# Loading the block start offsets for the edge DMAs four at a time in the sorted path's degree stage

A Trainium2 kernel in Tile, reviewed for correctness before it was run.

## The reference

~~~python
import numpy as np
import jax
import jax.numpy as jnp
def _softmax(x, axis=-1):
    return jax.nn.softmax(x, axis=axis)
def _gelu(x):
    return jax.nn.gelu(x, approximate=True)
def _silu(x):
    return jax.nn.silu(x)
def _sigmoid(x):
    return jax.nn.sigmoid(x)
def _layernorm(x, axis=-1, eps=1e-05):
    m = jnp.mean(x, axis=axis, keepdims=True)
    v = jnp.var(x, axis=axis, keepdims=True)
    return (x - m) / jnp.sqrt(v + eps)
def _scatter_add(tgt, idx, src, axis=0):
    return tgt.at[idx].add(src)
def _segment_sum(src, seg, n):
    return jax.ops.segment_sum(src, seg, n)
kernel_name = 'mk_gnn_resnorm_d1_gnn_r16_9d0d69'
def setup_inputs(seed: int=0):
    np.random.seed(seed)
    _w = jnp.asarray
    def _rec_inputs():
        import jax
        import jax.numpy as jnp
        _gk = jax.random.key(seed)
        x = -0.0003713 + 1 * jax.random.normal(jax.random.fold_in(_gk, 1), (6250, 256), jnp.float32)
        src = jax.random.randint(jax.random.fold_in(_gk, 2), (100000,), 0, 6250, jnp.int32)
        dst = jax.random.randint(jax.random.fold_in(_gk, 3), (100000,), 0, 6250, jnp.int32)
        _o = jnp.argsort(dst, stable=True)
        src = src[_o]
        dst = dst[_o]
        return (x, src, dst)
    x, src, dst = _rec_inputs()
    def _L0_gnn_setup():
        import jax, jax.numpy as jnp
        import numpy as np
        N_NODES = 3125
        def _gcn_layer(h_in, W, b, src, dst, norm_edge, n_nodes):
            h = h_in @ W
            msg = h[src] * norm_edge[:, None]
            agg = jax.ops.segment_sum(msg, dst, num_segments=n_nodes)
            return agg + b
        key = jax.random.key(seed)
        ks = jax.random.split(key, 8)
        n, c_in, c_out = (N_NODES, 256, 256)
        hid = 2 * c_out
        E = 50000
        x = jax.random.normal(ks[0], (n, c_in), dtype=jnp.float32)
        edge_index = jax.random.randint(ks[1], (2, E), 0, n, dtype=jnp.int64)
        def glorot(k, fan_in, fan_out):
            s = jnp.sqrt(6.0 / (fan_in + fan_out)).astype(jnp.float32)
            return jax.random.uniform(k, (fan_in, fan_out), jnp.float32, -s, s)
        return {'x': x, 'edge_index': edge_index, 'W1': glorot(ks[2], c_in, hid), 'b1': jnp.zeros((hid,), jnp.float32), 'W2': glorot(ks[3], hid, hid), 'b2': jnp.zeros((hid,), jnp.float32), 'W3': glorot(ks[4], hid, c_out), 'b3': jnp.zeros((c_out,), jnp.float32)}
    _L0_gnn_all = _L0_gnn_setup()
    _L0_gnn_in = {k: v for k, v in _L0_gnn_all.items() if k in ('W1', 'b1', 'W2', 'b2', 'W3', 'b3')}
    del _L0_gnn_all
    return {'x': x, 'src': src, 'dst': dst, 'L0_gnn_W1': _L0_gnn_in['W1'], 'L0_gnn_b1': _L0_gnn_in['b1'], 'L0_gnn_W2': _L0_gnn_in['W2'], 'L0_gnn_b2': _L0_gnn_in['b2'], 'L0_gnn_W3': _L0_gnn_in['W3'], 'L0_gnn_b3': _L0_gnn_in['b3']}
def reference(x, src, dst, L0_gnn_W1, L0_gnn_b1, L0_gnn_W2, L0_gnn_b2, L0_gnn_W3, L0_gnn_b3):
    import jax
    import jax.numpy as jnp
    def _L0_gnn_ref(x, edge_index, W1, b1, W2, b2, W3, b3):
        import jax, jax.numpy as jnp
        import numpy as np
        N_NODES = 3125
        def _gcn_layer(h_in, W, b, src, dst, norm_edge, n_nodes):
            h = h_in @ W
            msg = h[src] * norm_edge[:, None]
            agg = jax.ops.segment_sum(msg, dst, num_segments=n_nodes)
            return agg + b
        n = x.shape[0]
        loops = jnp.arange(n, dtype=edge_index.dtype)
        src = jnp.concatenate([edge_index[0], loops])
        dst = jnp.concatenate([edge_index[1], loops])
        deg = jax.ops.segment_sum(jnp.ones_like(dst, dtype=x.dtype), dst, num_segments=n)
        dinv = jnp.where(deg > 0, jax.lax.rsqrt(deg), 0.0)
        norm_edge = dinv[src] * dinv[dst]
        h = x
        for W, b in ((W1, b1), (W2, b2), (W3, b3)):
            h = jax.nn.relu(_gcn_layer(h, W, b, src, dst, norm_edge, n))
        return h
    edge_index = jnp.stack([src, dst])
    x = _layernorm(x + _L0_gnn_ref(x, edge_index, L0_gnn_W1, L0_gnn_b1, L0_gnn_W2, L0_gnn_b2, L0_gnn_W3, L0_gnn_b3), axis=-1)
    return x
_drawn_inputs = setup_inputs
def setup_inputs(seed=0):
    import zlib
    import numpy as np
    out = dict(_drawn_inputs(seed))
    spreads = {'L0_gnn_b1': (0.0, 0.267), 'L0_gnn_b2': (0.0, 0.1), 'L0_gnn_b3': (0.0, 0.1)}
    factors = {'L0_gnn_W1': 8.0}
    for name, (base, spread) in spreads.items():
        noise = np.random.default_rng([zlib.crc32(name.encode()), seed]).standard_normal(out[name].shape)
        drawn = base * np.exp(spread * noise) if base else spread * noise
        out[name] = jnp.asarray(drawn.astype(out[name].dtype))
    for name, factor in factors.items():
        out[name] = (out[name] * factor).astype(out[name].dtype)
    return out
~~~

## The kernel before

This version passed the check below.

Parts that the change does not touch are left out, as marked.

~~~python
from collections import deque
from contextlib import ExitStack
import concourse.bass as bass
import concourse.tile as tile
from concourse import mybir
from concourse.bass import ds
from concourse.masks import make_identity
from concourse._compat import with_exitstack
F32 = mybir.dt.float32
F32R = mybir.dt.float32r
BF16 = mybir.dt.bfloat16
I32 = mybir.dt.int32
U8 = mybir.dt.uint8
AF = mybir.ActivationFunctionType
ALU = mybir.AluOpType
DVE = mybir.EngineType.DVE
SP = mybir.EngineType.SP
POOL = mybir.EngineType.Pool
ACT = mybir.EngineType.Activation
P = 128
EPS = 1e-5
Q = 125
KF = 16
CAP = KF * P
GRP = 10
SOON = 2
HASTE = 2
LATE = 6
TO_PE = 5
HOTS = 4
PIECE = 5
SPLIT_ROWS = (12, 9, 20)
LOANED = 3
EAGER = 9
PACE = 24
LANDING = 8
HOMEWARD = 8
QUIET = 300
AT_ONCE = 3
RETURN = 6
SHORT = 6
COPIED = 3
SPARE = 1
COUNTING = 3
FEW = 22
BOTH_FROM = 26
BOTH_LAG = 5
SPLIT = ((0, 0, BOTH_LAG), (3, 4, 8), (0, 0, 10))
EXTRAS_AFTER = (3, 6, 9, 11, 13, 15, 17)
TEAM = 4
TEAMS = 3
HOME = 17
USED_UP = 7
TAIL = 4
MANY = 29
BEGUN = 3
SOONER = -2
SLOW_START = 5
ADVANCE = (0, 12, 17, 22, 27, 32, 37)
AT_HOME = 2
ALONE = 2
G = 5
GB = Q // G
WIDE = 5
EVEN = Q // 16 * 16
FRONT = 5152
BACK = 5216
def by_rows(queue, tile_rows, dram_rows, store=False):
    for s in (slice(0, EVEN), slice(EVEN, Q)):
        if store:
            queue.dma_start(out=dram_rows[s], in_=tile_rows[s])
        else:
            queue.dma_start(out=tile_rows[s], in_=dram_rows[s])
@with_exitstack
def general_path(ctx: ExitStack, tc: tile.TileContext, x, flat, wts, load_w3, room, out):
    nc = tc.nc
    w1_sb, w2_sb, w3_sb, b1, b2_sb, b3 = wts
    N, C = x.shape
    HID = w1_sb.shape[2]
    EC = flat.shape[1]
    E = flat.shape[0] * EC
    NB = (N + P - 1) // P
    NPAD = NB * P
    NBIN = NB + 1
    LAST = N - (NB - 1) * P
    NCH = (E + NB * (P - 1)) // P
    NST = NCH + 2
    KC = C // P
    KH = HID // P
    const = ctx.enter_context(tc.tile_pool(name="const", bufs=1))
    dram = ctx.enter_context(tc.tile_pool(name="dram", bufs=1, space=bass.MemoryType.DRAM))
    table0 = dram.tile([NPAD, C], F32, name="table0")
    table1 = dram.tile([NPAD, HID], F32, name="table1")
    table2 = dram.tile([NPAD, C], F32, name="table2")
    binned = dram.tile([P * NST, 1], I32, name="binned")
    b1_sb = const.tile([P, HID], F32, name="b1_sb")
    nc.scalar.dma_start(out=b1_sb, in_=bass.AP(tensor=b1.tensor, offset=b1.offset, ap=[[0, P], [1, HID]]))
    b3_sb = const.tile([P, C], F32, name="b3_sb")
    nc.scalar.dma_start(out=b3_sb, in_=bass.AP(tensor=b3.tensor, offset=b3.offset, ap=[[0, P], [1, C]]))
    agg = const.tile([P, NB, HID], F32, name="agg")
    dinv = const.tile([P, NB], F32, name="dinv")
    ident = const.tile([P, P], F32, name="ident")
    make_identity(nc, ident)
    cols_i = const.tile([P, P], I32, name="cols_i")
    nc.gpsimd.iota(cols_i, pattern=[[1, P]], base=0, channel_multiplier=0)
    cols = const.tile([P, P], F32, name="cols")
    nc.vector.tensor_copy(cols, cols_i)
    ones = const.tile([P, P], F32, name="ones")
    nc.vector.memset(ones, 1.0)
    sidx = const.tile([P, NST], I32, name="sidx")
    dlo = const.tile([P, NST], F32, name="dlo")
    blk_of = const.tile([1, NST], I32, name="blk_of")
    with tc.tile_pool(name="edges", bufs=1) as ep, \
            tc.tile_pool(name="scan", bufs=1) as sp, \
            tc.tile_pool(name="xin", bufs=4) as xp, \
            tc.tile_pool(name="ps_small", bufs=1, space=bass.MemoryType.PSUM) as pss:
        J = max(j for j in range(1, 25) if EC % j == 0)
        both = room[:, :2 * EC].bitcast(I32).rearrange("p (c t) -> p c t", t=2)
        nc.sync.dma_start(out=both, in_=flat)
        src_i = ep.tile([P, EC], I32, name="src_i", tag="e1")
        nc.vector.tensor_copy(src_i, both[:, :, 0])
        dst_i = ep.tile([P, EC], I32, name="dst_i", tag="e0")
        nc.vector.tensor_copy(dst_i, both[:, :, 1])
        pad = ep.tile([P, NST], I32, name="pad", tag="g0")
        nc.gpsimd.memset(pad, N * 256 + P)
        nc.sync.dma_start(out=binned.rearrange("(p g) o -> p (g o)", p=P), in_=pad)
        upper = ep.tile([P, P], F32, name="upper")
        part_i = ep.tile([P, 1], I32, name="part_i")
        nc.gpsimd.iota(part_i, pattern=[[0, 1]], base=0, channel_multiplier=1)
        part = ep.tile([P, 1], F32, name="part")
        nc.vector.tensor_copy(part, part_i)
        nc.vector.tensor_scalar(upper, cols, part, None, op0=ALU.is_gt)
        upper_eq = ep.tile([P, P], F32, name="upper_eq")
        nc.vector.tensor_scalar(upper_eq, cols, part, None, op0=ALU.is_ge)
        blk_i = ep.tile([P, EC], I32, name="blk_i", tag="e2")
# ... lines 136 to 142 left out
        cnt = ep.tile([P, NBIN], F32, name="cnt")
        for b in range(NBIN):
            eq = sp.tile([P, EC], BF16, name="eq")
            nc.vector.tensor_scalar(eq, blk, float(b), None, op0=ALU.is_equal, op1=ALU.add,
                                    accum_out=cnt[:, b:b + 1])
        tot_ps = pss.tile([P, NBIN], F32, name="tot_ps")
        nc.tensor.matmul(tot_ps, lhsT=ones, rhs=cnt, start=True, stop=True)
        tot_i = ep.tile([P, NBIN], I32, name="tot_i")
        nc.vector.tensor_scalar(tot_i, tot_ps, float(P - 1), None, op0=ALU.add)
        nch_i = ep.tile([P, NBIN], I32, name="nch_i")
        nc.vector.tensor_single_scalar(nch_i, tot_i, 7, op=ALU.logical_shift_right)
        nch = ep.tile([P, NBIN], F32, name="nch")
        nc.vector.tensor_copy(nch, nch_i)
        end = ep.tile([P, NBIN], F32, name="end")
        nc.vector.tensor_tensor_scan(end, ones[:, :NBIN], nch, 0.0, op0=ALU.mult, op1=ALU.add)
        first = ep.tile([P, NBIN], F32, name="first")
        nc.vector.tensor_sub(first, end, nch)
        before_ps = pss.tile([P, NBIN], F32, name="before_ps")
        nc.tensor.matmul(before_ps, lhsT=upper, rhs=cnt, start=True, stop=True)
        base = ep.tile([P, NBIN], F32, name="base")
        nc.vector.tensor_scalar(base, first, float(P), -1.0, op0=ALU.mult, op1=ALU.add)
        off = ep.tile([P, NBIN], F32, name="off")
# ... lines 165 to 167 left out
        for b in range(NBIN):
            mask = sp.tile([P, EC], I32, name="mask")
            nc.vector.tensor_scalar(mask, blk, float(b), None, op0=ALU.is_equal)
            rank = sp.tile([P, EC], F32, name="rank")
            nc.vector.tensor_tensor_scan(rank, ones[:, 0:1].to_broadcast([P, EC]), mask, off[:, b:b + 1], op0=ALU.mult, op1=ALU.add)
            nc.vector.copy_predicated(pos, mask, rank)
        pos_i = ep.tile([P, EC], I32, name="pos_i", tag="e0")
        nc.vector.tensor_copy(pos_i, pos)
        chunk_i = ep.tile([P, EC], I32, name="chunk_i", tag="e1")
        nc.vector.tensor_single_scalar(chunk_i, pos_i, 7, op=ALU.logical_shift_right)
        row_i = ep.tile([P, EC], I32, name="row_i", tag="e2")
        nc.vector.tensor_single_scalar(row_i, pos_i, P - 1, op=ALU.bitwise_and)
        extra = ep.tile([P, EC + J * (P + NB)], F32, name="extra")
        addr = extra[:, :EC].bitcast(I32)
        nc.vector.scalar_tensor_tensor(addr, row_i, float(NST), chunk_i, op0=ALU.mult, op1=ALU.add)
        for j in range(EC):
            st = nc.gpsimd.indirect_dma_start(
                out=binned, out_offset=bass.IndirectOffsetOnAxis(ap=addr[:, j:j + 1], axis=0),
                in_=packed[:, j:j + 1], in_offset=None)
            tc.declare_no_dep(st.ins, group="scatter", reason="every edge has a place of its own")
            tc.add_to_no_dep_group("scatter", st.ins)
        totc_ps = pss.tile([NB, 1], F32, name="totc_ps")
        nc.tensor.matmul(totc_ps, lhsT=cnt[:, :NB], rhs=ones[:, 0:1], start=True, stop=True)
        totc_i = ep.tile([NB, 1], I32, name="totc_i")
        nc.vector.tensor_scalar(totc_i, totc_ps, float(P - 1), None, op0=ALU.add)
        nchc_i = ep.tile([NB, 1], I32, name="nchc_i")
        nc.vector.tensor_single_scalar(nchc_i, totc_i, 7, op=ALU.logical_shift_right)
        nchc = ep.tile([NB, 1], F32, name="nchc")
        nc.vector.tensor_copy(nchc, nchc_i)
        endc_ps = pss.tile([NB, 1], F32, name="endc_ps")
        nc.tensor.matmul(endc_ps, lhsT=upper_eq[:NB, :NB], rhs=nchc, start=True, stop=True)
        endc = ep.tile([NB, 1], F32, name="endc")
        nc.vector.tensor_copy(endc, endc_ps)
        chunk_no = ep.tile([NB, NST], I32, name="chunk_no", tag="g1")
        nc.gpsimd.iota(chunk_no, pattern=[[1, NST]], base=0, channel_multiplier=0)
        ended = ep.tile([NB, NST], F32, name="ended")
        nc.vector.tensor_scalar(ended, chunk_no, endc, None, op0=ALU.is_ge)
        for c0 in range(0, NST, 512):
            c1 = min(NST, c0 + 512)
            bo_ps = pss.tile([1, 512], F32, name="bo_ps")
            nc.tensor.matmul(bo_ps[:, :c1 - c0], lhsT=ones[:NB, 0:1], rhs=ended[:, c0:c1], start=True, stop=True)
            nc.vector.tensor_scalar(blk_of[:, c0:c1], bo_ps[:, :c1 - c0], float(NB - 1), None, op0=ALU.min)
        cols_b = ep.tile([P, P], BF16, name="cols_b")
        nc.vector.tensor_copy(cols_b, cols)
        lo_b = ep.tile([P, EC], BF16, name="lo_b")
        nc.vector.tensor_copy(lo_b, lo_i)
        blk_b = ep.tile([P, EC], BF16, name="blk_b")
        nc.vector.tensor_copy(blk_b, blk)
        deg_ps = pss.tile([P, NB], F32, name="deg_ps")
# ... lines 217 to 228 left out
        deg = ep.tile([P, NB], F32, name="deg")
        nc.vector.tensor_scalar(deg, deg_ps, 1.0, None, op0=ALU.add)
        root = ep.tile([P, NB], F32, name="root")
        nc.scalar.activation(root, deg, AF.Sqrt)
        nc.vector.reciprocal(dinv, root)
        real = ep.tile([P, 1], F32, name="real")
        nc.vector.tensor_scalar(real, part, float(LAST), None, op0=ALU.is_lt)
        nc.vector.tensor_mul(dinv[:, NB - 1:NB], dinv[:, NB - 1:NB], real)
        for b in range(NB):
            n = min(P, N - b * P)
            x_t = xp.tile([P, C], F32, name="x_t")
            if n < P:
# ... lines 241 to 244 left out
        got = ep.tile([P, NST], I32, name="got", tag="g0")
        nc.sync.dma_start(out=got, in_=binned.rearrange("(p g) o -> p (g o)", p=P))
        nc.vector.tensor_single_scalar(sidx, got, 8, op=ALU.logical_shift_right)
        got_lo = ep.tile([P, NST], I32, name="got_lo", tag="g1")
# ... lines 249 to 251 left out
    onehot = ctx.enter_context(tc.tile_pool(name="onehot", bufs=6))
    work = ctx.enter_context(tc.tile_pool(name="work", bufs=2))
    small = ctx.enter_context(tc.tile_pool(name="small", bufs=4))
    ps_acc = ctx.enter_context(tc.tile_pool(name="ps_acc", bufs=4, space=bass.MemoryType.PSUM))
    ps_tr = ctx.enter_context(tc.tile_pool(name="ps_tr", bufs=2, space=bass.MemoryType.PSUM))
    ps_mm = ctx.enter_context(tc.tile_pool(name="ps_mm", bufs=2, space=bass.MemoryType.PSUM))
    AHEAD = 3
    def aggregate(table, width):
        accs = {}
        def sums(g):
# ... lines 262 to 265 left out
            hot = onehot.tile([P, P], F32, name="hot")
            nc.vector.tensor_scalar(hot, cols, dlo[:, g:g + 1], None, op0=ALU.is_equal)
            acc = ps_acc.tile([P, HID], F32, name="acc")
            nc.tensor.matmul(acc[:, :width], lhsT=hot, rhs=row[:, :width], start=True, stop=True)
            block = nc.values_load(blk_of[0:1, g:g + 1], engines=[DVE], min_val=0, max_val=NB - 1,
                                   skip_runtime_bounds_check_because="a count of ended bins, clamped to NB - 1")
            accs[g] = acc, block
        with tc.manual_schedule():
            for g in range(NCH + AHEAD):
                if g < NCH:
                    sums(g)
                if g >= AHEAD:
                    acc, block = accs.pop(g - AHEAD)
                    where = agg[:, ds(block, 1), :width].rearrange("p o w -> p (o w)")
                    nc.vector.tensor_add(where, where, acc[:, :width])
    def transposed(b, width):
        k_n = width // P
        z = work.tile([P, HID], F32, name="z")
        nc.scalar.activation(z[:, :width], agg[:, b, :width], AF.Copy, scale=dinv[:, b:b + 1])
        zt_ps = ps_tr.tile([P, KH, P], F32, name="zt_ps")
        for k in range(k_n):
            nc.tensor.transpose(zt_ps[:, k, :], z[:, k * P:(k + 1) * P], ident)
        zt = work.tile([P, KH, P], F32, name="zt")
# ... lines 289 to 291 left out
    for b in range(NB):
        zt = transposed(b, C)
        y_ps = ps_mm.tile([P, HID], F32, name="mm")
        for k in range(KC):
            nc.tensor.matmul(y_ps, lhsT=zt[:, k, :], rhs=w1_sb[:, k, :], start=(k == 0), stop=(k == KC - 1))
        y = work.tile([P, HID], F32, name="y")
# ... lines 298 to 302 left out
    for b in range(NB):
        zt = transposed(b, HID)
        ht_ps = ps_mm.tile([P, KH, P], F32, name="mm")
# ... lines 306 to 309 left out
        ht = work.tile([P, KH, P], F32, name="ht")
        for f in range(KH):
            nc.scalar.activation(ht[:, f, :], ht_ps[:, f, :], AF.Relu, bias=b2_sb[:, f:f + 1])
        u_ps = ps_mm.tile([P, HID], F32, name="mm")
# ... lines 314 to 318 left out
    eps = const.tile([P, 1], F32, name="eps")
    nc.vector.memset(eps, EPS)
    for b in range(NB):
        n = min(P, N - b * P)
        xr = work.tile([P, C], F32, name="xr")
        nc.sync.dma_start(out=xr[:n], in_=x[b * P:b * P + n, :])
        y = work.tile([P, HID], F32, name="y")
        nc.vector.scalar_tensor_tensor(y[:n, :C], agg[:n, b, :C], dinv[:n, b:b + 1], b3_sb[:n],
                                       op0=ALU.mult, op1=ALU.add)
        r = work.tile([P, C], F32, name="r")
        nc.vector.scalar_tensor_tensor(r[:n], y[:n, :C], 0.0, xr[:n], op0=ALU.max, op1=ALU.add)
        stats = small.tile([P, nc.vector.BN_STATS_DIM], F32, name="stats")
        nc.vector.bn_stats(stats[:n], r[:n])
        mv = small.tile([P, nc.vector.BN_AGGR_DIM], F32, name="mv")
        nc.vector.bn_aggr(mv[:n], stats[:n])
        sd = small.tile([P, 1], F32, name="sd")
        nc.scalar.activation(sd[:n], mv[:n, 1:2], AF.Sqrt, bias=eps[:n])
        rs = small.tile([P, 1], F32, name="rs")
        nc.vector.reciprocal(rs[:n], sd[:n])
        o = work.tile([P, C], F32, name="o")
# ... lines 339 to 344 left out
def sorted_path(ctx: ExitStack, tc: tile.TileContext, x, edges, starts, found, wts, biases, room, late, out):
    nc = tc.nc
    w1_sb, w2_sb, w3_sb = wts
    b1, b2_sb, b3 = biases
    d, nxt, ones, line, more, ends = found
    load_x, late_w, load_w2, load_w3 = late
    N, C = x.shape
    HID = w1_sb.shape[2]
    EC = d.shape[1]
    NB = N // Q
    KC = C // P
    KH = HID // P
    NG = NB // GRP
    CUTS = NB // PIECE
    const = ctx.enter_context(tc.tile_pool(name="sconst", bufs=1))
    dram = ctx.enter_context(tc.tile_pool(name="sdram", bufs=1, space=bass.MemoryType.DRAM))
    tables = [dram.tile([N + 1, w], F32, name=f"tab{i}") for i, w in enumerate((C, HID, 2 * C))]
    both_halves = dram.tile([N + 1, 2 * C], F32, name="both")
    kept = dram.tile([MANY, Q, NB * Q], U8, name="kept")
    dinvs = dram.tile([TEAM * TEAMS, Q], F32, name="dinvs")
    all_parts = const.tile([P, NB, 2 * C], F32R, name="parts")
    parts = all_parts[:Q]
    src = const.tile([P, NB, KF], I32, name="ssrc")
    dlo = const.tile([P, NB, KF + 1], F32, name="sdlo")
    rest = const.tile([P, NG, 2], I32, name="rest")
    dinv = const.tile([Q, NB], F32, name="sdinv")
    NW = -(-MANY * GB // Q)
    late_slots = const.tile([P, 2, GB], BF16, name="late_slots")
    early = ctx.enter_context(ExitStack())
    back = early.enter_context(tc.tile_pool(name="sback", bufs=1, side="right")).tile([P, BACK], F32, name="back")
    one = early.enter_context(ExitStack())
    slots = one.enter_context(tc.tile_pool(name="sslots", bufs=1, side="right")).tile([P, NW, 2, Q], BF16, name="slots")
    ps_mat = ctx.enter_context(tc.tile_pool(name="sps_mat", bufs=1, space=bass.MemoryType.PSUM))
    mat_bank = ps_mat.tile([P, HID], F32, name="mat_ps")
    win_bank = ps_mat.tile([P, HID], F32, name="win_ps")
    ident_r = const.tile([P, P], F32R, name="ident_r")
    ident = ident_r.bitcast(F32)
    cols = const.tile([P, P], F32, name="scols")
    loops = const.tile([P, P], U8, name="loops")
    own0 = const.tile([Q, 1], F32, name="own0")
# ... lines 385 to 403 left out
    def all_windows():
        for t in window_order:
            yield from windows(t)
            seen.add(t)
            if t == MANY * GB // Q:
                w = MANY * GB % Q
                nc.vector.tensor_copy(late_slots, slots[:, t, :, w:w + GB])
        places.append(late_place)
    searches = all_windows()
    def windows(t):
# ... lines 414 to 426 left out
        for h in range(2):
            c0, c1 = h * half, min(EC, (h + 1) * half)
            row_ps = yield from one_of_common(0)
            nc.tensor.matmul(row_ps[:Q, :c1 - c0], lhsT=sel, rhs=d[:, c0:c1], start=True, stop=True)
# ... lines 431 to 435 left out
            common.append(row_ps)
        more = scratch[:Q, 800:801]
        nc.vector.scalar_tensor_tensor(more, in_row[:, 0:1], in_row[:, 1:2], tot[:, 1:2], op0=ALU.add, op1=ALU.mult)
        at = scratch[:Q, 808:809].bitcast(I32)
        nc.vector.scalar_tensor_tensor(at, tot[:, 0:1], float(EC), more, op0=ALU.mult, op1=ALU.add)
        yield LATE if t == 0 else 2 * LATE
        got = scratch[:Q, 816:1072].bitcast(I32).rearrange("p (e t) -> p e t", t=2)
        nc.gpsimd.indirect_dma_start(
            out=got.rearrange("p e t -> p (e t)"), out_offset=None, in_=edges,
            in_offset=bass.IndirectOffsetOnAxis(ap=at[:, 0:1], axis=0))
        yield LATE
# ... lines 447 to 470 left out
    with tc.tile_pool(name="sdeg1", bufs=1) as dp1, tc.tile_pool(name="sdeg", bufs=2) as dp, \
            tc.tile_pool(name="ps_deg", bufs=2, space=bass.MemoryType.PSUM) as psd:
        ed = dp1.tile([P, NB, KF, 2], I32, name="ed")
        last_x = dp1.tile([P, GRP * C], F32, name="last_x")[:Q].rearrange("p (b c) -> p b c", b=GRP)
        def load_edges(eng, queue, blocks):
            for b in blocks:
                at = nc.values_load(starts[0:1, b:b + 1], engines=[eng], min_val=0, max_val=edges.shape[0] - CAP,
                                    skip_runtime_bounds_check_because="a count of edges, behind which CAP more places are filled")
                with nc.allow_non_contiguous_dma(reason="a run of edges over the partitions"):
                    queue.dma_start(out=ed[:, b], in_=edges[ds(at, CAP), :].rearrange("(p j) t -> p j t", p=P))
        def x_of(g):
            return last_x if g == NB - GRP else rows_of(back if g >= 2 * GRP else room, g)
        VS = Q + 1
        same = dp1.tile([P, P], F32, name="same")
        keys_i = dp1.tile([P, G * NB], I32, name="keys_i")
        base_i = dp1.tile([P, NB], I32, name="base_i")
        low_i = dp1.tile([P, 2], I32, name="slow_i")
        low = dp1.tile([P, 2], F32, name="slow")
        ones_b = dp1.tile([P, 1], BF16, name="ones_b")
        step = dp1.tile([P, Q], F32, name="step")
        eps = const.tile([P, 1], F32, name="seps")
        zero = dp1.tile([1, HID], F32, name="szero")
        keys = const.tile([P, G * NB], BF16, name="keys")
        own_i = dp1.tile([Q, 1], I32, name="sown_i")
        member = dp1.tile([P, NB], BF16, name="member")
        hot_rest = dp1.tile([P, NG, Q], BF16, name="hot_rest")
# ... lines 497 to 506 left out
        def beyond():
            behind = dp1.tile([P, NB], F32, name="behind")
            nc.vector.tensor_sub(behind, ends, more)
            here = dp1.tile([P, NB], F32, name="here")
            nc.vector.tensor_scalar(here, behind, low[:, 0:1], None, op0=ALU.is_le)
            nc.vector.scalar_tensor_tensor(here, ends, low[:, 0:1], here, op0=ALU.is_gt, op1=ALU.mult)
            nc.vector.scalar_tensor_tensor(behind, line[:, :NB], float(CAP - P * EC), behind, op0=ALU.add, op1=ALU.subtract)
            nc.vector.scalar_tensor_tensor(behind, behind, low[:, 0:1], here, op0=ALU.add, op1=ALU.mult)
            place = dp1.tile([P, NG], F32, name="place")
            nc.vector.reduce_sum(place, behind.rearrange("p (g b) -> p g b", b=GRP), axis=mybir.AxisListType.X)
            place_i = dp1.tile([P, NG], I32, name="place_i")
            nc.vector.tensor_single_scalar(place_i, place, float(P * EC), op=ALU.add)
            for g in range(NG):
                nc.gpsimd.indirect_dma_start(
                    out=rest[:, g], out_offset=None, in_=edges,
                    in_offset=bass.IndirectOffsetOnAxis(ap=place_i[:, g:g + 1], axis=0))
        def rest_counted():
            of = dlo[:, :, KF]
            nc.vector.tensor_tensor(of.rearrange("p (g b) -> p g b", b=GRP), rest[:, :, 1:2].to_broadcast([P, NG, GRP]),
                                    base_i.rearrange("p (g b) -> p g b", b=GRP), op=ALU.subtract)
            nc.vector.tensor_single_scalar(member, of, 0.0, op=ALU.is_ge)
            nc.vector.scalar_tensor_tensor(member, of, float(Q), member, op0=ALU.is_lt, op1=ALU.mult)
            node = dp1.tile([P, NB], F32, name="node")
            nc.vector.tensor_mul(node, of, member)
            nodes = dp1.tile([P, NG], F32, name="nodes")
            nc.vector.reduce_sum(nodes, node.rearrange("p (g b) -> p g b", b=GRP), axis=mybir.AxisListType.X)
            nc.vector.tensor_tensor(hot_rest, cols[:, :Q].unsqueeze(1).to_broadcast([P, NG, Q]),
                                    nodes.unsqueeze(2).to_broadcast([P, NG, Q]), op=ALU.is_equal)
        def counted(g):
            gs = slice(g, g + GRP)
            nc.vector.tensor_tensor(dlo[:, gs, :KF], ed[:, gs, :, 1],
                                    base_i[:, gs].unsqueeze(2).to_broadcast([P, GRP, KF]), op=ALU.subtract)
            near = dp.tile([P, 2, GRP, KF], BF16, name="near")
            nc.vector.tensor_scalar(near[:, 0], dlo[:, gs, :KF], float(Q), float(P), op0=ALU.min, op1=ALU.subtract)
            nc.vector.tensor_scalar(near[:, 1], near[:, 0], -1.0, None, op0=ALU.mult)
            every = cols[:, :VS].unsqueeze(1).to_broadcast([P, GRP, VS])
            full = dp.tile([P, GRP, VS], BF16, name="sfull")
            nc.vector.tensor_tensor(full, every, dlo[:, gs, KF - 1:KF].to_broadcast([P, GRP, VS]), op=ALU.is_gt)
            begun = dp.tile([P, GRP, VS], BF16, name="begun")
            nc.vector.tensor_tensor(begun, every, dlo[:, gs, 0:1].to_broadcast([P, GRP, VS]), op=ALU.is_gt)
            part_ps = psd.tile([VS, GRP, KF], F32, name="part_ps")
            full_ps = psd.tile([VS, GRP], F32, name="full_ps")
# ... lines 549 to 555 left out
            below = dp.tile([VS, GRP, KF], F32, name="sbelow")
            nc.vector.tensor_scalar(below, part_ps, low[:VS, 1:2], None, op0=ALU.is_lt)
            n_part = dp.tile([VS, GRP], F32, name="n_part")
            nc.vector.reduce_sum(n_part, below, axis=mybir.AxisListType.X)
            n_below = dp.tile([VS, GRP], F32, name="n_below")
            nc.vector.scalar_tensor_tensor(n_below, full_ps, float(KF), n_part, op0=ALU.mult, op1=ALU.add)
            deg_ps = psd.tile([Q, GRP], F32, name="sdeg_ps")
            nc.tensor.matmul(deg_ps, lhsT=step[:VS, :], rhs=n_below, start=True, stop=False)
            nc.tensor.matmul(deg_ps, lhsT=hot_rest[:, g // GRP, :], rhs=member[:, gs], start=False, stop=True)
            root = dp.tile([Q, GRP], F32, name="sroot")
# ... lines 566 to 578 left out
        def in_parts(g):
            gs = slice(g, g + GRP)
            nc.scalar.copy(parts[:, gs, :C], x_of(g))
            nc.vector.tensor_sub(parts[:, gs, C:], x_of(g), parts[:, gs, :C].bitcast(F32))
        with tc.manual_schedule():
            load_edges(SP, nc.sync, [g + b for g in range(0, NB, GRP) for b in range(4)])
            load_edges(ACT, nc.scalar, [g + b for g in range(0, NB, GRP) for b in range(4, 8)])
# ... lines 586 to 591 left out
            for table in (*tables, both_halves):
                nc.sync.dma_start(out=table[N:N + 1, :], in_=zero[:, :table.shape[1]])
            nc.vector.tensor_copy(cols, keys_i[:, :P])
            nc.vector.tensor_copy(ident_r, same)
# ... lines 596 to 606 left out
            for k in range(NG + 2):
# ... lines 608 to 612 left out
                if k == NG - 1:
                    nc.vector.tensor_copy(src, ed[:, :, :, 0])
            while not seen:
                next(searches)
# ... lines 617 to 620 left out
    MW = -(-NB * Q // 4 // 8) * 8
    made, *used = places = [room[:Q, n * MW:(n + 1) * MW].bitcast(U8)[:, :NB * Q].rearrange("p (k v) -> p k v", v=Q)
                            for n in range(3)]
    late_place = scratch[:Q, :MW].bitcast(U8)[:, :NB * Q].rearrange("p (k v) -> p k v", v=Q)
    HW = -(-WIDE * (Q + G * NB) // 2 // 4) * 4
# ... lines 626 to 640 left out
    onehot = ctx.enter_context(tc.tile_pool(name="sonehot", bufs=1))
    hot_homes = deque(onehot.tile([P, HOTS, Q], F32R, name=f"shot{n}") for n in range(3))
    work = ctx.enter_context(tc.tile_pool(name="swork", bufs=2))
    store = ctx.enter_context(tc.tile_pool(name="sstore", bufs=1)).tile([P, 2 * HID], F32, name="st")[:Q]
# ... lines 645 to 649 left out
    small = ctx.enter_context(tc.tile_pool(name="ssmall", bufs=4))
    hot_stores = deque(hot_rooms)
    pieces = one.enter_context(tc.tile_pool(name="spieces", bufs=5))
    def split_rows_of(stack, name, i, width):
        pool = stack.enter_context(tc.tile_pool(name=name, bufs=1))
        return deque(pool.tile([P, 2 * width], F32R, name=f"halves{n}") for n in range(SPLIT_ROWS[i]))
    split = split_rows_of(one, "sfirst_split", 0, C)
    nc.sync.dma_start(out=b1_sb, in_=bass.AP(tensor=b1.tensor, offset=b1.offset, ap=[[0, P], [1, HID]]))
    ps_cols = ctx.enter_context(tc.tile_pool(name="sps_cols", bufs=1, space=bass.MemoryType.PSUM))
    near = ps_cols.tile([P, 512], F32, name="near_cols")
    near_cols = near[:, :G * NB]
    nc.vector.tensor_copy(near_cols, keys)
    ps_sum = ctx.enter_context(tc.tile_pool(name="sps_sum", bufs=1, space=bass.MemoryType.PSUM))
    accs = [ps_sum.tile([P, HID], F32, name=f"sacc{n}") for n in range(3)]
    mm_bank = ps_sum.tile([P, HID], F32, name="smm")
    tr_bank = ps_sum.tile([P, HID], F32, name="str")
    common += accs + [mm_bank, tr_bank, mat_bank]
    def counts(blocks, places):
        def bank_for_pair():
            return common.popleft() if len(common) > SPARE and len(full) < COUNTING else None
        def place_for(n):
            for place in places:
                last = owner.get(id(place))
                if last is None or (last in stored if last >= FEW else last < finished):
                    owner[id(place)] = blocks[n]
                    place_of[blocks[n]] = place
                    return True
            return False
        def compared(out, numbers):
            shape = list(out.shape)
            nc.vector.tensor_tensor(out, near_cols[:, :shape[2]].unsqueeze(1).to_broadcast(shape),
                                    numbers.unsqueeze(2).to_broadcast(shape), op=ALU.is_equal)
        hot, owner, stored = {}, {}, set()
        total = len(blocks) * GB
        ticks = 0
        bank, pair, full, whole = None, [], [], []
# ... lines 686 to 690 left out
        def copied(now_on):
            while whole and whole[0][0] <= now_on:
                _, n = whole.pop(0)
                place = place_of[blocks[n]]
                own = place[:, blocks[n], :]
                nc.vector.tensor_tensor(own, own, loops[:Q, :Q], op=ALU.add)
                by_rows(nc.sync, place.rearrange("p k v -> p (k v)"), kept[blocks[n]], store=True)
                stored.add(blocks[n])
                if blocks[n] < FEW:
                    there.append(now + 1)
            while full and full[0][0] <= now_on:
                _, counted_in, ms = full.pop(0)
                n, u = divmod(ms[0], GB)
                place = place_of[blocks[n]]
                nc.scalar.copy(place[:, :, u * G:(u + len(ms)) * G].rearrange("p k (t r) -> p t k r", r=G),
                               counted_in[:Q, :len(ms) * 256].rearrange("p (t v) -> p t v", v=256)[:, :, :NB * G]
# ... lines 707 to 710 left out
        for s in range(total + 4):
            if s < total and s % GB == 0:
                while any(g // Q not in seen for g in (blocks[s // GB] * GB, blocks[s // GB] * GB + GB - 1)):
                    yield 1
            if s < total and s % WIDE == 0:
                t, w = divmod(blocks[s // GB] * GB + s % GB, Q)
                hot_stores.rotate(-1)
                hot_lo = hot_stores[-1][:, :WIDE * Q].rearrange("p (w v) -> p w v", v=Q)
# ... lines 719 to 722 left out
            if s < total and s % WIDE == 2:
                t, w = divmod(blocks[s // GB] * GB + s % GB + 1, Q)
                compared(hot[s // WIDE][1][:, 3:], slots[:, t, 1, w:w + WIDE - 3])
            copied(ticks)
# ... lines 727 to 756 left out
    def carved(words):
        nonlocal cut
        cut += words
        assert cut <= tail.shape[1]
        return tail[:, cut - words:cut]
    RING = 3
# ... lines 763 to 879 left out
    SW = -(-PIECE * Q // 4)
# ... lines 881 to 884 left out
    NS = len(early_slices)
# ... lines 886 to 930 left out
    def home():
# ... lines 932 to 934 left out
        for b in sorted(waiting):
            if runs and runs[-1][-1] == b - 1 and len(runs[-1]) < 4:
                runs[-1].append(b)
            else:
                runs.append([b])
        for run in runs:
            b, e = run[0], run[-1] + 1
            by_rows(nc.sync, parts[:, b:e].bitcast(F32), tables[2][b * Q:e * Q, :].rearrange("(b p) c -> p b c", p=Q))
            final.update((k, now + LANDING) for k in range(b, e))
# ... lines 944 to 947 left out
    def dense_place(m):
        return late_place if m == MANY else places[1 if m == 2 else m if m < 2 else (m - 1) % 3]
    begun_rows = {k + n for k in ADVANCE for n in range(PIECE)}
    left_rows = [k for k in range(NB) if k not in begun_rows]
# ... lines 952 to 957 left out
    def spot(m, k):
        return min(ADVANCE[1:]) + left_rows.index(k) if m == 2 else k
    def fetch(b, chunk):
        m = len(there)
# ... lines 962 to 972 left out
    def last_counts(hots):
# ... lines 974 to 977 left out
        for w in range(0, GB, WIDE):
            for out, numbers in ((hot_lo, late_slots[:, 0, w:w + WIDE]), (hot_key[:, :3], late_slots[:, 1, w:w + 3]),
                                 (hot_key[:, 3:], late_slots[:, 1, w + 3:w + WIDE])):
                shape = list(out.shape)
                nc.vector.tensor_tensor(out, near_cols[:, :shape[2]].unsqueeze(1).to_broadcast(shape),
                                        numbers.unsqueeze(2).to_broadcast(shape), op=ALU.is_equal)
                yield 1
            for u in range(0, WIDE, 2):
                n = min(2, WIDE - u)
                for k in range(n):
                    nc.tensor.matmul(bank[:Q, k * 256:][:, :G * NB], lhsT=hot_lo[:, u + k], rhs=hot_key[:, u + k], start=True, stop=True)
# ... lines 989 to 998 left out
    def layer(i, width, gathered, dense, after, rows, first=0, spacing=1.0, extras=(), carried=None):
# ... lines 1000 to 1003 left out
        idle.clear()
        idle.update(acc=accs[:2] if i == 1 else list(accs), acc_d=[mm_bank, win_bank, mat_bank])
        if i == 0:
            del idle["acc"]
# ... lines 1008 to 1015 left out
        for m in range(len(dense)):
            cuts += [(m, k, n) for k, n in left_pieces] if i == 2 and m < BEGUN else [(m, c * PIECE, PIECE) for c in order]
        work = [(m, k + n, p, n) for p, (m, k, count) in enumerate(cuts) for n in range(count)]
        if i == 2:
            idle["acc_d"] = [win_bank]
# ... lines 1021 to 1025 left out
        def go_fixed(chunk):
            for item in list(fixed):
                if item[0] <= chunk:
                    wait = next(item[1], None)
# ... lines 1030 to 1033 left out
        def go(chunk):
            for item in list(going):
                if item[0] <= chunk + late:
                    wait = next(item[1], None)
                    if wait is None:
                        going.remove(item)
                    else:
                        item[0] = chunk + late + min(wait, item[2])
        def need(chunk, name, most):
            nonlocal late
# ... lines 1044 to 1058 left out
        def ended(chunk, b, acc, bank="acc"):
            most = LATE if chunk < total - 2 * KF else 1
            going.append([chunk + late + min((3, 1, LATE)[i], most), after(b, acc, bank), most])
            for item in going:
                item[2] = most
        team_ended[0] = lambda steps_: going.append([now + late + 1, steps_, LATE])
        hots = []
        def more_hots():
            c0 = len(hots) * HOTS
            n = min(HOTS, len(gathered) * (KF + 1) - c0)
            if n > 0:
                at = gathered[0] * (KF + 1) + c0
# ... lines 1071 to 1076 left out
        def converted(m, k, n):
            piece = pieces.tile([Q, PIECE, Q], F32R, name="piece")
# ... lines 1079 to 1122 left out
        def product(c):
# ... lines 1124 to 1137 left out
            for k, row in several:
# ... lines 1139 to 1142 left out
                if row.dtype != F32R:
                    hot = hot.bitcast(F32)
                size = min(row.shape[1], HID)
                for c0 in range(0, row.shape[1], size):
                    nc.tensor.matmul(acc[:Q, :size], lhsT=hot, rhs=row[:, c0:c0 + size], start=(i != 0 and k == c0 == 0),
                                     stop=(k == KF and c0 + size == row.shape[1]))
            halves = several[0][1]
            if i == 1 and halves in loaned:
# ... lines 1151 to 1160 left out
        bank = "acc_d" if i == 2 else "acc"
        with tc.manual_schedule():
            more_hots()
            to_sum = highs = lows = 0
# ... lines 1165 to 1240 left out
    def after1(b, acc, bank):
        got = []
        yield from take("zs", 2)
        zs = work.tile([Q, HID], F32, name="szs")
# ... lines 1245 to 1275 left out
    def after2(b, acc, bank):
# ... lines 1277 to 1279 left out
        zs = work.tile([Q, HID], F32, name="szs")
# ... lines 1281 to 1378 left out
    def after3(b, acc, bank):
# ... lines 1380 to 1383 left out
        both = work.tile([Q, HID], F32, name="szs")
# ... lines 1385 to 1397 left out
        stats = small.tile([Q, nc.vector.BN_STATS_DIM], F32, name="sstats")
        nc.vector.bn_stats(stats, r)
        mv = small.tile([Q, nc.vector.BN_AGGR_DIM], F32, name="smv")
        nc.vector.bn_aggr(mv, stats)
        sd = small.tile([Q, 1], F32, name="ssd")
        nc.scalar.activation(sd, mv[:, 1:2], AF.Sqrt, bias=eps[:Q])
        yield SOON
        rs = small.tile([Q, 1], F32, name="srs")
# ... lines 1406 to 1448 left out
    hot_homes.append(ctx.enter_context(tc.tile_pool(name="slate_hot", bufs=1)).tile([P, HOTS, Q], F32R, name="shot3"))
# ... lines 1450 to 1452 left out
    own_row = two.enter_context(tc.tile_pool(name="sown_row", bufs=1)).tile([P, HID], F32, name="own_row")[:Q]
# ... lines 1454 to 1460 left out
    b3_sb = ctx.enter_context(tc.tile_pool(name="slate_bias", bufs=1)).tile([P, C], F32, name="sb3")
    nc.sync.dma_start(out=b3_sb, in_=bass.AP(tensor=b3.tensor, offset=b3.offset, ap=[[0, P], [1, C]]))
    pieces = ctx.enter_context(tc.tile_pool(name="slate_pieces", bufs=6))
    split = split_rows_of(ctx, "ssplit", 2, C)
    last_hot = ctx.enter_context(tc.tile_pool(name="slast_hot", bufs=1)).tile([P, WIDE * Q], BF16, name="last_hot")
# ... lines 1466 to 1469 left out
def kernel_body(ctx: ExitStack, tc: tile.TileContext, x, edges, dst, w1, b1, w2, b2, w3, b3, out):
    nc = tc.nc
    N, C = x.shape
    HID = w1.shape[1]
    NB = N // Q
    NT = NB + 1
    EC = (edges.shape[0] - CAP) // P
    KC = C // P
    KH = HID // P
    flat = edges[:P * EC, :].rearrange("(p c) t -> p c t", p=P)
    wpool = ctx.enter_context(tc.tile_pool(name="weights", bufs=1))
    w13 = wpool.tile([P, KC * HID], F32, name="w13")
    w1_sb = w13.rearrange("p (k n) -> p k n", n=HID)
    w3_sb = w13.rearrange("p (k n) -> p k n", n=C)
    w2_sb = wpool.tile([P, KH, HID], F32, name="w2_sb")
    b2_sb = wpool.tile([P, KH], F32, name="b2_sb")
    room = wpool.tile([P, FRONT], F32, name="room")
    d = wpool.tile([P, EC], F32, name="d")
    nxt = wpool.tile([P, 1], F32, name="nxt")
    ones = wpool.tile([P, 1], F32, name="fones")
    starts = wpool.tile([1, NT], I32, name="starts")
    other = wpool.tile([1, 1], I32, name="other")
    line = wpool.tile([P, NT], F32, name="line")
    more = wpool.tile([P, NB], F32, name="more")
    ends = wpool.tile([P, NB], F32, name="ends")
    with tc.tile_pool(name="find", bufs=1) as fp, \
            tc.tile_pool(name="ps_find", bufs=1, space=bass.MemoryType.PSUM) as psf:
        d_i = fp.tile([P, EC], I32, name="d_i")
        next_i = fp.tile([P, 1], I32, name="next_i")
        far_i = fp.tile([P, EC], I32, name="far_i")
        def load_x(queue, to, g):
            by_rows(queue, to, x[g * Q:(g + GRP) * Q, :].rearrange("(b p) c -> p b c", p=Q))
        def late_w():
# ... lines 1503 to 1509 left out
        thr_i = fp.tile([P, NT], I32, name="thr_i")
        thr = fp.tile([P, NT], F32, name="thr")
        own_i = fp.tile([NT, 1], I32, name="own_i")
        own = fp.tile([NT, 1], F32, name="own_thr")
        ident = fp.tile([P, P], F32, name="fident")
        within = fp.tile([P, NB], F32, name="within")
        warm = fp.tile([1, 1], F32, name="warm")
        with tc.manual_schedule():
# ... lines 1518 to 1535 left out
            full = fp.tile([P, NT], F32, name="full")
            nc.vector.tensor_scalar(full, thr, nxt, None, op0=ALU.is_gt)
            sel = fp.tile([P, NT], F32, name="sel")
            nc.vector.scalar_tensor_tensor(sel, thr, d[:, 0:1], full, op0=ALU.is_gt, op1=ALU.subtract)
            half = (EC + 1) // 2
            row_ps = [psf.tile([NT, half], F32, name=f"row_ps{h}") for h in range(2)]
            tot_ps = psf.tile([NT, 2], F32, name="ftot_ps")
# ... lines 1543 to 1547 left out
            falls = fp.tile([P, 2, EC], F32, name="falls")
# ... lines 1549 to 1551 left out
            parts = fp.tile([NT, 2], F32, name="parts")
            for h in range(2):
                c0, c1 = h * half, min(EC, (h + 1) * half)
                below = fp.tile([NT, half], F32, name=f"below{h}")
                nc.vector.tensor_scalar(below[:, :c1 - c0], row_ps[h][:, :c1 - c0], own, None, op0=ALU.is_lt, op1=ALU.add,
                                        accum_out=parts[:, h:h + 1])
            tot = fp.tile([NT, 2], F32, name="ftot")
            nc.vector.tensor_copy(tot, tot_ps)
            in_row = fp.tile([NT, 1], F32, name="in_row")
            nc.vector.scalar_tensor_tensor(in_row, parts[:, 0:1], parts[:, 1:2], tot[:, 1:2], op0=ALU.add, op1=ALU.mult)
            at = fp.tile([NT, P], F32, name="at")
            nc.vector.scalar_tensor_tensor(at, tot[:, 0:1].to_broadcast([NT, P]), float(EC),
                                           in_row.to_broadcast([NT, P]), op0=ALU.mult, op1=ALU.add)
            line_ps = psf.tile([P, NT], F32, name="line_ps")
            nc.tensor.matmul(line_ps, lhsT=at, rhs=ident[:NT, :NT], start=True, stop=True)
            bad = fp.tile([P, 1], F32, name="bad")
            nc.vector.reduce_sum(bad, falls, axis=mybir.AxisListType.XY)
            bad_ps = psf.tile([1, 1], F32, name="bad_ps")
# ... lines 1570 to 1572 left out
            length = fp.tile([P, NB], F32, name="length")
# ... lines 1574 to 1576 left out
            over = fp.tile([1, NB], F32, name="over")
            n_over = fp.tile([1, 1], F32, name="n_over")
# ... lines 1579 to 1589 left out
_INS = ["x", "edges", "dst", "L0_gnn_W1", "L0_gnn_b1", "L0_gnn_W2", "L0_gnn_b2", "L0_gnn_W3", "L0_gnn_b3"]
def kernel(**inputs):
# ... lines 1592 to 1608 left out
    for name in _INS:
        a = arrays[name]
        feeds[f"in_{name}"] = a
        args.append(nc.dram_tensor(f"in_{name}", a.shape, mybir.dt.from_np(a.dtype), kind="ExternalInput").ap())
    args.append(nc.dram_tensor("out_0", inputs["x"].shape, F32, kind="ExternalOutput").ap())
# ... lines 1614 to 1618 left out
~~~

## The change

The sorted path fetches one run of `CAP` edges for each of the 50 node blocks, at an offset that must first be read from `starts` into a register of the issuing engine. The change replaces one register load per block with one multi-value load per four neighbouring blocks, then issues the four edge DMAs from the returned values. The SP and ACT lists already come in runs of four, so fewer register loads should stand in front of the first DMAs and the edges should arrive sooner.

~~~diff
--- before.py
+++ after.py
@@ -472,13 +472,19 @@
             tc.tile_pool(name="ps_deg", bufs=2, space=bass.MemoryType.PSUM) as psd:
         ed = dp1.tile([P, NB, KF, 2], I32, name="ed")
         last_x = dp1.tile([P, GRP * C], F32, name="last_x")[:Q].rearrange("p (b c) -> p b c", b=GRP)
         def load_edges(eng, queue, blocks):
-            for b in blocks:
-                at = nc.values_load(starts[0:1, b:b + 1], engines=[eng], min_val=0, max_val=edges.shape[0] - CAP,
-                                    skip_runtime_bounds_check_because="a count of edges, behind which CAP more places are filled")
-                with nc.allow_non_contiguous_dma(reason="a run of edges over the partitions"):
-                    queue.dma_start(out=ed[:, b], in_=edges[ds(at, CAP), :].rearrange("(p j) t -> p j t", p=P))
+            blocks = list(blocks)
+            for n in range(0, len(blocks), 4):
+                b0, m = blocks[n], min(4, len(blocks) - n)
+                if blocks[n:n + m] != list(range(b0, b0 + m)):
+                    m = 0
+                _, ats = nc.values_load_multi_w_load_instructions(
+                    starts[0:1, b0:b0 + 4], engines=[eng], min_val=0, max_val=edges.shape[0] - CAP,
+                    skip_runtime_bounds_check_because="a count of edges, behind which CAP more places are filled")
+                for b, at in zip(range(b0, b0 + 4), ats):
+                    with nc.allow_non_contiguous_dma(reason="a run of edges over the partitions"):
+                        queue.dma_start(out=ed[:, b], in_=edges[ds(at, CAP), :].rearrange("(p j) t -> p j t", p=P))
         def x_of(g):
             return last_x if g == NB - GRP else rows_of(back if g >= 2 * GRP else room, g)
         VS = Q + 1
         same = dp1.tile([P, P], F32, name="same")
~~~

## The check

The check is the build for the chip, then a run in the instruction-level simulator with its race detector on. The run must end, and the outputs must be finite and agree with the reference within bounds. The ways it can end:

A. it passes
B. a data race: two accesses to the same memory (SBUF, PSUM or DRAM) that nothing orders, a PSUM bank conflict among them
C. a semaphore race: a wait that different increments can meet, or an increment or clear that is not ordered with a wait and can change what the wait sees
D. deadlock or hang: instructions wait on each other for ever, whether the build finds the cycle, the simulator stops, or the run times out
E. NaN or inf turns up in an output or on the way
F. wrong values: finite, but they differ from the reference by more than the check allows
G. a read of memory that was never written or still holds another tile's data, or an access out of bounds
H. the build refuses the kernel: no space, an operand or instruction that the hardware rules do not allow, or a check of the builder such as low-precision accumulation
I. the chip stops the program with an error

## The review, before the run

Sizes: `N` = 6250 and `Q` = 125, so `NB` = 50. `starts` is `[1, NT]` = `[1, 51]`, and `ed` is `[P, 50, 16, 2]` int32.

**SP and ACT lists: safe.** `[g + b for g in range(0, NB, GRP) for b in range(4)]` gives 0..3, 10..13, ..., 40..43. Every slice of four is contiguous, so `b0:b0 + 4` names exactly those blocks. ACT gives 4..7, ..., 44..47. The highest column of `starts` read is 47, and the highest `ed` index is 47. That is 20 DMAs each, as before.

**The remaining blocks: least trust.** SP and ACT cover eight blocks of every ten. Blocks 8, 9, 18, 19, 28, 29, 38, 39, 48 and 49 must come from somewhere, because `counted(g)` reads `ed[:, gs, :, 1]` for whole groups and `src` copies all of `ed[:, :, :, 0]`. The call is among the lines left out. `load_edges` takes an engine and a queue, and `POOL` is defined beside `SP` and `ACT`, so a third call with pairs is by far the likeliest form.

The new body cannot serve such a list. It computes `m`, and sets `m = 0` when the slice is not contiguous. Nothing after that uses `m`. The load is always `starts[0:1, b0:b0 + 4]`, and the loop is always `zip(range(b0, b0 + 4), ats)`.

Trip by trip, for the list 8, 9, 18, 19, 28, 29, 38, 39, 48, 49:
- n = 0: the slice is [8, 9, 18, 19], so `m` = 0. Blocks 8, 9, 10 and 11 are loaded. Blocks 18 and 19 are skipped, while 10 and 11 are loaded a second time.
- n = 4: the slice is [28, 29, 38, 39]. Blocks 28..31 are loaded, and 38 and 39 are skipped.
- n = 8: the slice is [48, 49], `m` = 2 and contiguous. The load is still `starts[0:1, 48:52]` on 51 columns, and the loop reaches `ed[:, 50]` and perhaps `ed[:, 51]` on 50 blocks.

The last trip leaves both tensors. If slicing checks bounds, tracing stops there. If the slice is clamped to three values, `b` = 50 still indexes past `ed`.

If nothing checks, the Trainium skill's "DMA: Bandwidth & Descriptors" says that an SBUF pattern past the end of its tensor touches whatever is allocated next in that partition. Here that is 128 bytes per extra block. Even then blocks 18, 19, 38 and 39 of `ed` are never written. `counted(10)` reads 18 and 19 and the `src` copy reads all four, and unwritten source numbers would then drive row gathers.

Other orders do not help. One call per pair also ends with 48:52. Grouping as 8, 18, 28, 38, 48, ... starts a slice at 48 as well. Only a path that loads these blocks without `load_edges` would escape.

**Ordering.** A doubled load of blocks 10, 11, 30 and 31 writes the same bytes from another queue. These are Tile tiles, so the write-after-write is tracked. The values are equal in any case.

**Registers.** Four values are live at once instead of one, but the total number of loads does not grow for SP and ACT. This is a small risk.

**Bounds on the DRAM side.** `starts[50]` is a count of edges, not above `edges.shape[0] - CAP`, so `edges[ds(at, CAP)]` itself would stay inside.

**Layout and dtype.** The DMA's shapes, `rearrange("(p j) t -> p j t", p=P)` and int32 dtype are unchanged. PSUM banks, matmul flags and numerics are untouched.

The fault is an access outside `starts` and `ed`, with unwritten blocks of `ed` behind it. It may surface as a builder's refusal, so H is the nearest rival. A remains for the case that the hidden lines fetch the pairs some other way.

A 0.13, B 0.02, C 0.01, D 0.02, E 0.03, F 0.05, G 0.43, H 0.30, I 0.01

Forecast: G.

## The result

The version read memory that it had not written, or went out of bounds.

~~~text
RuntimeError: Attempt to read data for sbuf tensor ed_206 (id: 53) accessed memory that's partially uninitialized
~~~

## Why

The fault is that `load_edges` works out whether a slice of its block list is a run of neighbours, and then acts as if it always were:

`if blocks[n:n + m] != list(range(b0, b0 + m)):`
`    m = 0`

Nothing after that reads `m`. The register load takes `starts[0:1, b0:b0 + 4]`, and the DMA loop runs over `zip(range(b0, b0 + 4), ats)`. Neither consults `blocks` beyond the first element of the slice. The old code wrote `ed[:, b]` for every `b` in `blocks`. The new code writes four columns counted up from every fourth element.

For the two calls that are printed this makes no difference, provided the load hands back four values. The SP list is 0..3, 10..13, ..., 40..43, and the ACT list is 4..7, ..., 44..47. Each slice of four is a run, so all 40 of those blocks are written.

Ten blocks remain: 8, 9, 18, 19, 28, 29, 38, 39, 48, 49. Whatever loads them is in lines left out. If it passes them in ascending order as one list, the trips go as follows:

- n = 0: the slice [8, 9, 18, 19] is not a run, yet blocks 8, 9, 10, 11 are loaded. Blocks 18 and 19 get nothing.
- n = 4: the slice [28, 29, 38, 39] loads 28..31. Blocks 38 and 39 get nothing.
- n = 8: the slice [48, 49] asks for 48..51, two of which lie beyond the 50 blocks of `ed`.

Columns 18, 19, 38 and 39 of `ed` then never receive a DMA. `counted(g)` reads ten blocks at once through `ed[:, gs, :, 1]`, and the copy into `src` reads `ed[:, :, :, 0]` over all blocks. Either read covers mostly written columns and a few unwritten ones, which fits "partially uninitialized" on `ed_206`.

The message narrows the hidden call. A separate call for each pair would still write both of its blocks, and would leave nothing in `ed` unwritten. So if every load hands back four values, some of the remaining blocks reach `load_edges` in a list with gaps inside a slice of four.

Several points are not settled. The message does not name the reading instruction. The exact order of the hidden list is unknown. No message about columns 48 to 51 is printed, so whether that trip occurred, was clamped or was let through is open. A load that returned fewer than four values would also leave gaps, since `zip` stops at the shorter side; nothing printed excludes it.

No repair is shown. The smallest one the code supports (not run) lets `m` be the length of the real run that starts at `blocks[n]`, at most four. It then loads `starts[0:1, b0:b0 + m]`, pairs the values with `blocks[n:n + m]`, and advances `n` by `m` instead of by 4. If the load hands back `m` values, each listed block is then loaded once and no other, which by the code removes both the gap and the overrun. Filling `ed` with zeros beforehand would silence this message and no more, because the missing edges would still be missing.

The DRAM slice `edges[ds(at, CAP), :]`, its `rearrange` and the value bounds are carried over unchanged and have no part in this.

## On a chip

By the code it would do harm: the skipped columns of `ed` would hold whatever SBUF held before, and they feed both the degree counts and the source numbers in `src`, so wrong results are to be expected. If the trip for blocks 48 to 51 also runs, the Trainium skill's "DMA: Bandwidth & Descriptors" says that writes past the tensor land in whatever is allocated next in the partition. No chip run is shown.

## The review in hindsight

The review was right, and the deciding step was following `m`: "Nothing after that uses `m`", then the n = 0 trip in which "Blocks 18 and 19 are skipped". It reached this although the call for those blocks is left out, by asking which blocks the two printed calls do not cover.

Its weighting was off in one place. The close names "an access outside `starts` and `ed`, with unwritten blocks of `ed` behind it", so it puts the overrun first. The tool reported the unwritten read, and no refusal by the builder came, to which H had been given 0.30.

The sentence "One call per pair also ends with 48:52" is true, but it passes over a useful distinction. With one call per pair every block of `ed` would still be written, so, if every load hands back four values, the message seen points to a list with gaps inside a slice of four.

## What to carry to other kernels

When a loop over an explicit list of indices is batched, check that the batch body still takes its indices from the list and not from the first element plus a fixed count. Trace every caller, above all those whose lists have gaps or a length that the batch size does not divide, and compare the set of written columns with the set that is read. A variable that is set in a guard and not read afterwards may mark a special case that is not handled.
